# A change to a kernel

A Trainium2 kernel in raw Bass. Each change is traced through the code before it is run; then its result is given, and at the end why.

## The inputs

From the reference program:

~~~python
kernel_name = 'mk_perceiver_d2_seqx_r2_989c77'
~~~

The reference program's inputs, by name, type and shape:

~~~text
x: float32 [1, 512, 512]
ctx_1024: float32 [1, 8192, 512]
L0_xattn_W_Q: float32 [512, 512]
L0_xattn_b_Q: float32 [512]
L0_xattn_W_K: float32 [512, 512]
L0_xattn_b_K: float32 [512]
L0_xattn_W_V: float32 [512, 512]
L0_xattn_b_V: float32 [512]
L0_xattn_W_O: float32 [512, 512]
L0_xattn_b_O: float32 [512]
L0_attn_W_in: float32 [512, 512]
L0_attn_Kx: float32 [256, 1, 3]
L0_attn_Kz: float32 [256, 1, 3]
L0_attn_W_xproj: float32 [48, 256]
L0_attn_W_dt: float32 [256, 32]
L0_attn_b_dt: float32 [256]
L0_attn_A_log: float32 [256, 8]
L0_attn_D: float32 [256]
L0_attn_W_out: float32 [512, 512]
L0_ffn_wg: float32 [512, 8]
L0_ffn_W1: float32 [8, 512, 2048]
L0_ffn_b1: float32 [8, 2048]
L0_ffn_W2: float32 [8, 2048, 512]
L0_ffn_b2: float32 [8, 512]
L1_xattn_in_proj_weight: float32 [1536, 512]
L1_xattn_in_proj_bias: float32 [1536]
L1_xattn_out_w: float32 [512, 512]
L1_xattn_out_b: float32 [512]
L1_attn_Wq: float32 [512, 512]
L1_attn_Wk: float32 [512, 512]
L1_attn_Wv: float32 [512, 512]
L1_attn_Wb: float32 [512, 4]
L1_attn_conv_q: float32 [4, 512]
L1_attn_conv_k: float32 [4, 512]
L1_attn_conv_v: float32 [4, 512]
L1_attn_g_rms: float32 [128]
L1_attn_Wo: float32 [512, 512]
L1_attn_ln_g: float32 [512]
L1_attn_ln_b: float32 [512]
L1_ffn_router_w: float32 [8, 512]
L1_ffn_router_b: float32 [8]
L1_ffn_gate_w: float32 [8, 2048, 512]
L1_ffn_up_w: float32 [8, 2048, 512]
L1_ffn_down_w: float32 [8, 512, 2048]
~~~

## The kernel

This version passes the check below. Parts that the changes do not touch are left out, as marked.

~~~python
from contextlib import ExitStack
import concourse.bass as bass
from concourse import mybir
F32 = mybir.dt.float32
F32R = mybir.dt.float32r
I32 = mybir.dt.int32
U32 = mybir.dt.uint32
ALU = mybir.AluOpType
ACT = mybir.ActivationFunctionType
X = mybir.AxisListType.X
P = 128
TOK, D = 512, 512
TT, KD = TOK // P, D // P
# ... lines 14 to 16 left out
KT = KEYS // P
HEADS, DH = 16, 32
EPS = 1e-5
INNER, DSTATE, DTRANK = 256, 8, 32
DHEADS = 4
CONV = 4
EXPERTS, FF = 8, 2048
CAPACITY = int(TOK / EXPERTS * 1.25) + 1
# ... lines 25 to 31 stand in the diff
        self.sem, self.unit, self.total, self.base = sem, unit, 0, 0
    def up(self):
        self.total += self.unit
        return self.sem, self.unit
    def at(self, n):
        assert n > 0
        return self.sem, self.base + n * self.unit
    def all(self):
        assert self.total > 0
        return self.sem, self.total
class Core:
    def __init__(self, nc, ctx):
        self.nc, self.ctx = nc, ctx
        self.pe, self.act, self.dve, self.pool, self.sp = nc.tensor, nc.scalar, nc.vector, nc.gpsimd, nc.sync
        self.free, self.made = {1: [], 16: []}, 0
        self.psum = ctx.enter_context(nc.psum_tensor("psum", [P, 8, 512], F32))
        self.bank = [self.psum[:, b, :] for b in range(8)]
    def semaphore(self, stage, name, unit=1):
        if not self.free[unit]:
            self.made += 1
            self.free[unit].append(Signal(self.ctx.enter_context(self.nc.semaphore(f"{name}_{self.made}")), unit))
        s = self.free[unit].pop(0)
        s.base = s.total
        stage.callback(self.free[unit].append, s)
        return s
    def signals(self, stage, names):
# ... lines 58 to 63 stand in the diff
        self.nc.all_engine_barrier()
    def sb(self, stack, name, shape, dtype=F32):
        return stack.enter_context(self.nc.sbuf_tensor(name, shape, dtype))
def product(pe, out, lhs, rhs, start, stop):
    pe.matmul(out, lhs[0], rhs[0], start=start, stop=False)
    pe.matmul(out, lhs[0], rhs[1], start=False, stop=False)
    return pe.matmul(out, lhs[1], rhs[0], start=False, stop=stop)
class ProjectContext:
    ORDER = (("k", 0), ("v", 0), ("k", 1), ("v", 1))
    def __init__(self, c, A, S, x, const):
        self.c, self.A, self.S, self.x, self.const = c, A, S, x, const
    def run(self):
        c = self.c
        with ExitStack() as st:
            self.raw = c.sb(st, "w_raw", [P, 2, KD, D])
            self.w = {n: [c.sb(st, f"w{n}_{part}", [P, 2, KD, D], F32R) for part in ("high", "low")] for n in "kv"}
            self.bk = c.sb(st, "bk", [P, 2, KD])
            self.bv = c.sb(st, "bv", [P, 2, D])
            self.cx = c.sb(st, "cx", [P, KD, CHUNK])
            self.cparts = c.sb(st, "cparts", [P, 2, 2, KD, CHUNK], F32R)
            self.kparts = c.sb(st, "kparts", [P, 4, 2, CHUNK], F32R)
            self.vrow = c.sb(st, "vrow", [P, 2, HEADS, CHUNK // P, DH])
            self.w_high, self.w_low, self.ctx_high, self.ctx_low = c.signals(st, "w_high w_low ctx_high ctx_low")
            self.k_made, self.v_made, self.k_high, self.k_low, self.v_added = c.signals(st, "k_made v_made k_high k_low v_added")
            self.w_in = c.landings(st, "w_in_0 w_in_1 w_in_2 w_in_3")
            self.ctx_in, self.bias_in, self.x_in = c.landings(st, "ctx_in bias_in x_in")
            self.k_out = c.landings(st, "k_out_0 k_out_1 k_out_2 k_out_3")
            self.v_out = c.landings(st, "v_out_0 v_out_1")
            self.loads_and_stores(c.sp)
            self.products(c.pe)
            self.highs_and_key_stores(c.act)
            self.lows_and_values(c.dve)
            self.context_lows(c.pool)
            for s in (self.x_in, *self.k_out, *self.v_out):
                c.sp.wait_ge(*s.all())
            c.barrier()
    def loads_and_stores(self, sp):
        A, S = self.A, self.S
        def load_chunk(n):
            if n:
                sp.wait_ge(*self.ctx_low.at(n))
            sp.dma_start(self.cx[:], A["ctx"][n * P:(n + 1) * P, :].rearrange("p (k n) -> p k n", k=KD)).then_inc(*self.ctx_in.up())
        load_chunk(0)
        for i, (n, l) in enumerate(self.ORDER):
            if i > 1:
                sp.wait_ge(*self.w_low.at(i - 1))
            sp.dma_start(self.raw[:, i % 2], A["w" + n][l]).then_inc(*self.w_in[i].up())
            if i == 1:
                for layer in range(2):
                    sp.dma_start(self.bk[:, layer], A["bk"][layer]).then_inc(*self.bias_in.up())
                    sp.dma_start(self.bv[:, layer], A["bv"][layer].partition_broadcast(P)).then_inc(*self.bias_in.up())
        sp.dma_start(self.const[:], A["constants"]).then_inc(*self.x_in.up())
        sp.dma_start(self.x[:], A["x"].rearrange("(t p) d -> p t d", p=P)).then_inc(*self.x_in.up())
        for n in range(NCHUNK):
            for l in range(2):
                if l == 1 and n + 1 < NCHUNK:
                    load_chunk(n + 1)
                sp.wait_ge(*self.v_added.at((2 * n + l + 1) * 4))
                sp.dma_start(
                    S["v"][l].rearrange("h p t d -> p h (t d)")[:, :, n * (CHUNK // P) * DH:(n + 1) * (CHUNK // P) * DH],
                    self.vrow[:, l].rearrange("p h t d -> p h (t d)")).then_inc(*self.v_out[l].up())
    def products(self, pe):
        w, cparts, bank = self.w, self.cparts, self.c.bank
# ... lines 127 to 146 left out
    def highs_and_key_stores(self, act):
# ... lines 148 to 158 left out
        for n in range(NCHUNK):
            for l in range(2):
                for b in range(KD):
# ... lines 162 to 165 left out
                    act.activation(self.kparts[:, b, 0, :], self.c.bank[b], ACT.Identity, bias=self.bk[:, l, b:b + 1]).then_inc(*self.k_high.up())
                    act.wait_ge(*self.k_high.at(step))
                    act.wait_ge(*self.k_low.at(step))
                    for part in range(2):
                        act.dma_start(self.S["k"][l, part, b * P:(b + 1) * P, n * CHUNK:(n + 1) * CHUNK], self.kparts[:, b, part, :].bitcast(F32)).then_inc(*self.k_out[b].up())
            if n + 1 < NCHUNK:
                split_chunk(n + 1)
    def lows_and_values(self, dve):
        for i, (n, l) in enumerate(self.ORDER):
            dve.wait_ge(*self.w_high.at(i + 1))
            dve.tensor_tensor(self.w[n][1][:, l], self.raw[:, i % 2], self.w[n][0][:, l].bitcast(F32), ALU.subtract).then_inc(*self.w_low.up())
        dve.wait_ge(*self.bias_in.at(4))
# ... lines 178 to 191 left out
class Normalize:
    def __init__(self, c, st, x, name):
        self.c, self.x = c, x
        self.rows = c.sb(st, name + "_rows", [P, TT, D])
        self.cols = c.sb(st, name + "_cols", [P, KD, TOK])
        self.stats = c.sb(st, name + "_stats", [P, TT, 6])
        self.mv = c.sb(st, name + "_mv", [P, TT, 2])
        self.std = c.sb(st, name + "_std", [P, TT, 2])
        self.stat, self.root, self.row, self.turned, self.col = c.signals(st, f"{name}_stat {name}_root {name}_row {name}_turned {name}_col")
# ... lines 201 to 227 left out
        last = pe.matmul(bank, w[:, k, b * P:(b + 1) * P], xt[:, k, :], start=k == 0, stop=k == KD - 1)
    return last
class CrossAttention:
    KROWS = 3 * DH + 1
    QUADS, PARTS = KT // 4, 4
# ... lines 233 to 236 left out
    FIRST_BANK, OUT_BANK, SUM_BANK = 3, 6, 7
    def __init__(self, c, A, S, x, l):
        self.c, self.A, self.S, self.x, self.l = c, A, S, x, l
# ... lines 240 to 249 left out
    def run(self):
# ... lines 251 to 298 left out
        for at, which in ((0, 0), (1, 1), (2, 0)):
# ... lines 300 to 304 left out
        for at, which in ((0, 0), (1, 0), (2, 1)):
# ... lines 306 to 333 left out
    def loads(self, sp):
# ... lines 335 to 353 left out
    def on_pe(self, pe):
        c, ks, qs, vs, pt, bank = self.c, self.ks, self.qs, self.vs, self.pt, self.c.bank
# ... lines 356 to 398 left out
        def head(h):
            has_next = h + 1 < HEADS
            tiles = list(range(KT)) if has_next else []
# ... lines 402 to 427 left out
            for quad in range(2, self.QUADS):
                by_pool = quad - 1 in self.pool_quads(h)
# ... lines 430 to 483 left out
    def on_dve(self, dve):
        bank = self.c.bank
# ... lines 486 to 518 left out
        for h in range(HEADS):
            done, has_next = 0, h + 1 < HEADS
            for quad in range(self.QUADS):
                upto = KT if quad == self.QUADS - 3 else min(KT, done + self.first_tiles(quad))
# ... lines 523 to 543 left out
    def on_pool(self, pool):
        pt, step = self.pt, 0
        for h in range(HEADS):
            for quad in self.pool_quads(h):
                pool.wait_ge(*self.exp.at(h * KT + 4 * quad + 4))
                tiles = [4 * quad + j for j in range(4)]
# ... lines 550 to 560 left out
class SelectiveScan:
    CB, TAPS, RING = INNER // P, 3, 3
    STEPS = DSTATE * CB
    def __init__(self, c, A, x):
        self.c, self.A, self.x = c, A, x
    def run(self):
# ... lines 567 to 603 left out
    def loads(self, sp):
        sp.dma_start(self.chan[:], self.A["chan"]).then_inc(*self.chan_in.up())
        sp.dma_start(self.w_x[:], self.A["w_xproj"]).then_inc(*self.chan_in.up())
        sp.dma_start(self.w_in[:], self.A["w_in"]).then_inc(*self.w_in_in.up())
        sp.dma_start(self.w_dt[:], self.A["w_dt"]).then_inc(*self.w_dt_in.up())
        sp.dma_start(self.w_out[:], self.A["w_out"]).then_inc(*self.w_out_in.up())
    def on_pe(self, pe):
        c, CB, bank = self.c, self.CB, self.c.bank
# ... lines 612 to 655 left out
    def on_act(self, act):
        c, CB, bank = self.c, self.CB, self.c.bank
        self.norm.on_act(act)
        def silu(b):
# ... lines 660 to 694 left out
        c, CB, bank, chan = self.c, self.CB, self.c.bank, self.chan
# ... lines 696 to 738 left out
    def on_pool(self, pool):
# ... lines 740 to 759 left out
class Router:
    def __init__(self, c, st, l, norm, wr, br):
        n = f"route{l}_"
        self.c, self.norm, self.wr, self.br = c, norm, wr, br
        self.logits = c.sb(st, n + "logits", [P, TT, EXPERTS])
        self.best = c.sb(st, n + "best", [P, TT, 8])
        self.index = c.sb(st, n + "index", [P, TT, 8], U32)
        self.indexf = c.sb(st, n + "indexf", [P, TT, 8])
        self.hot = c.sb(st, n + "hot", [P, TT, 2, EXPERTS])
        self.rank = c.sb(st, f"rank{l}", [P, TT, EXPERTS])
        self.count = c.sb(st, f"count{l}", [P, EXPERTS])
        self.scored, self.logit, self.top, self.indexed, self.hot_made = c.signals(st, f"{n}scored {n}logit {n}top {n}indexed {n}hot")
        self.chosen_made, self.counted, self.rank_made = c.signals(st, f"{n}chosen {n}counted {n}rank")
# ... lines 773 to 785 left out
    def best_on_dve(self, dve):
# ... lines 787 to 797 left out
        for t in range(TT):
            for j in range(2):
                dve.tensor_scalar(self.hot[:, t, j, :], self.c.iota[:, 0:EXPERTS], self.indexf[:, t, j:j + 1], None, ALU.is_equal).then_inc(*self.hot_made.up())
        dve.wait_ge(*self.hot_made.at(2 * TT))
    def ranks_on_dve(self, dve):
        dve.wait_ge(*self.counted.at(1))
        dve.tensor_copy(self.count[:], self.c.bank[6][:, 0:EXPERTS]).then_inc(*self.rank_made.up())
# ... lines 805 to 818 stand in the diff
            n = f"moe{l}_"
            self.wr = c.sb(st, f"wr{l}", [P, KD, EXPERTS])
            self.br = c.sb(st, f"br{l}", [P, TT, EXPERTS])
# ... lines 822 to 827 stand in the diff
                self.tile_of = c.sb(st, "tile_of", [P, 4, EXPERTS])
                self.owner = c.sb(st, "owner", [1, TILES1, EXPERTS])
                self.ownerf = c.sb(st, "ownerf", [1, TILES1])
# ... lines 831 to 858 stand in the diff
                self.plan_on_pe(c.pe, self.router.hot[:, :, 0, :])
                self.plan_top1_on_act(c.act)
            else:
                c.sp.dma_start(self.wr[:], self.A["moe1_router"]).then_inc(*self.router_in.up())
                for t in range(TT):
                    c.sp.dma_start(self.br[:, t, :], self.A["moe1_router_b"].partition_broadcast(P)).then_inc(*self.router_in.up())
# ... lines 865 to 875 stand in the diff
        self.norm.on_pe(pe)
        self.router.scores_on_pe(pe)
        pe.wait_ge(*(self.router.chosen_made.at(1) if self.two else self.router.hot_made.at(2 * TT)))
# ... lines 879 to 883 left out
    def plan_top2_on_act(self, act):
        self.norm.on_act(act)
        act.wait_ge(*self.plan.at(1))
        act.activation(self.small[:, 0, :], self.small[:, 0, :], ACT.Exp).then_inc(*self.exped.up())
# ... lines 888 to 893 stand in the diff
        router.ranks_on_dve(dve)
        for t in range(TT):
            dve.tensor_scalar(prod[:, t, :], router.logits[:, t, :], router.best[:, t, 0:1], None, ALU.subtract).then_inc(*plan.up())
        total, weight, r, e, valid, slot = (self.small[:, k, :] for k in range(6))
# ... lines 898 to 905 left out
        dve.tensor_tensor(prod[:], hot, self.c.iota[:, None, 0:EXPERTS].to_broadcast([P, TT, EXPERTS]), ALU.mult).then_inc(*plan.up())
        dve.wait_ge(*plan.at(TT + 5))
        dve.tensor_reduce(e, prod[:], X, ALU.add).then_inc(*plan.up())
        dve.tensor_scalar(valid, r, float(CAPACITY), None, ALU.is_le).then_inc(*plan.up())
# ... lines 910 to 920 stand in the diff
        self.norm.on_dve(dve)
        router.best_on_dve(dve)
        dve.tensor_tensor(self.chosen[:], router.hot[:, :, 0, :], router.hot[:, :, 1, :], ALU.add).then_inc(*router.chosen_made.up())
        router.ranks_on_dve(dve)
        d, w1, w2, slot1, slot2 = (self.small[:, k, :] for k in range(5))
# ... lines 926 to 932 left out
        need, end, start, _ = (self.tile_of[:, k, :] for k in range(4))
# ... lines 934 to 953 left out
        dve.tensor_tensor(self.owner[:], end[0:1, None, :].to_broadcast([1, TILES1, EXPERTS]),
                          c.iota[0:1, 0:TILES1, None].to_broadcast([1, TILES1, EXPERTS]), ALU.is_le).then_inc(*plan.up())
        dve.wait_ge(*plan.at(13 + TT))
        dve.tensor_reduce(self.ownerf[:], self.owner[:], X, ALU.add).then_inc(*plan.up())
        dve.wait_ge(*plan.at(14 + TT))
# ... lines 959 to 974 stand in the diff
                g = j * self.pieces + w
# ... lines 976 to 997 stand in the diff
            for i in range(JB):
# ... lines 999 to 1064 stand in the diff
            act.wait_ge(*self.raw_in[g % self.RAW].at(g // self.RAW + 1))
# ... lines 1066 to 1210 stand in the diff
    return bank.rearrange("p (h n) -> p h n", h=DHEADS)
def flat(a):
    return a.rearrange("p h n -> p (h n)")
class DeltaRule:
    STEPS = (LEVELS - 1) * TT
    def __init__(self, c, A, x):
        self.c, self.A, self.x = c, A, x
    def run(self):
# ... lines 1219 to 1273 left out
    def loads(self, sp):
        for to, n, landed in zip(self.w, "qkvo", self.w_in):
            sp.dma_start(to[:], self.A["d_w" + n]).then_inc(*landed.up())
        sp.dma_start(self.taps[:], self.A["d_taps"]).then_inc(*self.small_in.up())
        sp.dma_start(self.wb[:], self.A["d_wb"]).then_inc(*self.small_in.up())
        sp.dma_start(self.g_rms[:], self.A["d_rms"]).then_inc(*self.small_in.up())
        sp.dma_start(self.ln[:, 0, :], self.A["d_lng"].partition_broadcast(P)).then_inc(*self.small_in.up())
        sp.dma_start(self.ln[:, 1, :], self.A["d_lnb"].partition_broadcast(P)).then_inc(*self.small_in.up())
# ... lines 1282 to 1289 left out
    def features_on_pe(self, pe):
        bank, cols = self.c.bank, self.norm.cols
# ... lines 1292 to 1316 left out
    def features_on_act(self, act):
        bank = self.c.bank
        def silu(n):
# ... lines 1320 to 1336 left out
        bank, taps = self.c.bank, self.taps
# ... lines 1338 to 1375 left out
        c, bank = self.c, self.c.bank
# ... lines 1377 to 1433 left out
        bank = self.c.bank
# ... lines 1435 to 1445 left out
        c, bank = self.c, self.c.bank
# ... lines 1447 to 1491 left out
        bank = self.c.bank
# ... lines 1493 to 1515 left out
        bank = self.c.bank
# ... lines 1517 to 1526 left out
        bank = self.c.bank
# ... lines 1528 to 1549 left out
    def output_on_pe(self, pe):
        bank, cols = self.c.bank, self.norm.cols
# ... lines 1552 to 1599 left out
def perceiver(nc, A, out):
    with ExitStack() as ctx:
        c = Core(nc, ctx)
# ... lines 1603 to 1629 stand in the diff
    i, j = np.arange(P)[:, None], np.arange(P)[None, :]
    level = [(i // (2 << n) == j // (2 << n)) & ((i >> n) % 2 == 1) & ((j >> n) % 2 == 0) for n in range(LEVELS)]
    parts = {
# ... lines 1633 to 1638 stand in the diff
def arrange(np, x, ctx_1024, **w):
    def rows(a, k=None):
# ... lines 1641 to 1650 left out
    A = {
# ... lines 1652 to 1696 left out
~~~

## The check

Each version is built for the chip and then run in the instruction-level simulator with its race detector on. The run must end, and the outputs must be finite and agree with the reference within bounds. A version can fail by a data race, a semaphore race, a deadlock, NaN or inf, wrong values, a read of memory that it has not written, or a refusal by the build. The simulator fills memory that was never written with NaN and refuses most reads of bytes that still belong to an earlier tile.

## Change 1, to the kernel above

~~~diff
--- before.py
+++ after.py
@@ -25,7 +25,7 @@
 FT = FF // P
 FB = FF // 512
 LEVELS = 7
-BY_POOL_0, BY_POOL_1 = (5,), (8, 10)
+BY_POOL_0, BY_POOL_1 = (1, 4, 7), (1, 4, 7, 10)
 TILES1 = (2 * TOK + EXPERTS * (P - 1)) // P
 class Signal:
     def __init__(self, sem, unit):
@@ -58,6 +58,8 @@
         return [self.semaphore(stage, n) for n in names.split()]
     def landings(self, stage, names):
         return [self.semaphore(stage, n, 16) for n in names.split()]
+    def pool_landings(self, names):
+        return [Signal(self.ctx.enter_context(self.nc.semaphore(f"{n}_{self.made}_pool")), 16) for n in names.split()]
     def barrier(self):
         for engine in (self.pe, self.act, self.dve, self.pool, self.sp):
             engine.drain()
@@ -805,14 +807,15 @@
         dve.tensor_copy(self.rank[:], self.c.bank[5][:, 0:TT * EXPERTS].rearrange("p (t e) -> p t e", t=TT)).then_inc(*self.rank_made.up())
         dve.wait_ge(*self.rank_made.at(2))
 class Experts:
-    AHEAD, OUT_BANK, JB = 3, 2, FT // FB
-    def __init__(self, c, A, x, l):
-        self.c, self.A, self.x, self.l = c, A, x, l
+    AHEAD, RAW, CUT, JB = 3, 6, 4, FT // FB
+    TURN_BANK, X_BANK, OUT_BANK = 4, 6, 7
+    def __init__(self, c, A, S, x, l):
+        self.c, self.A, self.S, self.x, self.l = c, A, S, x, l
         self.two = l == 1
         self.tiles = TILES1 if self.two else EXPERTS
         self.pieces = (3 if self.two else 2) * FB
-        self.RAW, self.CUT = (6, 4) if self.two else (4, 4)
         self.by_pool = BY_POOL_1 if self.two else BY_POOL_0
+        self.choices = 2 if self.two else 1
     def run(self):
         c, l = self.c, self.l
         with ExitStack() as st:
@@ -822,6 +825,7 @@
             self.small = c.sb(st, f"small{l}", [P, 6, TT])
             self.prod = c.sb(st, f"prod{l}", [P, TT, EXPERTS])
             self.chosen = c.sb(st, f"chosen{l}", [P, TT, EXPERTS])
+            self.row_of = c.sb(st, f"row_of{l}", [P, self.choices, TT], U32)
             self.norm = Normalize(c, st, self.x, f"ln_m{l}")
             self.router = Router(c, st, l, self.norm, self.wr, self.br)
             if self.two:
@@ -831,28 +835,28 @@
                 self.owneri = c.sb(st, "owneri", [1, TILES1], I32)
             self.raw = c.sb(st, n + "raw", [P, self.RAW, KD, 512])
             self.cut = c.sb(st, n + "cut", [P, self.CUT, 2, KD, 512], F32R)
-            self.xparts = c.sb(st, n + "xparts", [P, 2, TT, D], F32R)
-            self.sel = c.sb(st, n + "sel", [P, TT, P], F32R)
-            self.selw = c.sb(st, n + "selw", [P, TT, P])
-            self.sel2 = c.sb(st, n + "sel2", [P, TT, P])
-            self.selwt = c.sb(st, n + "selwt", [P, TOK])
-            self.slots = c.sb(st, n + "slots", [P, P])
-            self.xg = c.sb(st, n + "xg", [P, 2, KD, P], F32R)
+            self.xrow = c.sb(st, n + "xrow", [P, 2, D])
+            self.xg = c.sb(st, n + "xg", [P, 2, 2, KD, P], F32R)
             self.h = c.sb(st, n + "h", [P, FF])
             self.ht = c.sb(st, n + "ht", [P, 2, FT, P], F32R)
-            self.yrow = c.sb(st, n + "yrow", [P, D])
+            self.yrow = c.sb(st, n + "yrow", [P, 2, D])
             if not self.two:
-                self.bias1 = c.sb(st, n + "bias1", [P, FT])
-                self.bias2 = c.sb(st, n + "bias2", [P, D])
+                self.bias1 = c.sb(st, n + "bias1", [P, EXPERTS, FT])
+                self.bias2 = c.sb(st, n + "bias2", [P, 2, D])
                 self.act_out = c.sb(st, n + "act_out", [P, 2, self.JB, P])
-                self.bias_in, = c.landings(st, "expert_bias_in")
+                self.nothing = c.sb(st, n + "nothing", [P, D])
+                self.bias1_in, self.spare_out = c.landings(st, "bias1_in spare_out")
+                self.bias2_in = c.landings(st, "bias2_in_0 bias2_in_1")
             self.router_in, = c.landings(st, "router_in")
+            self.x_sent, *self.y_back = c.pool_landings("x_sent y_back_0 y_back_1 y_back_2 y_back_3")
             self.raw_in = c.landings(st, " ".join(f"raw_in_{r}" for r in range(self.RAW)))
-            self.zeroed, self.plan, self.exped, self.slot_made = c.signals(st, "zeroed plan exped slot_made")
-            self.xn_high, self.xn_low, self.high, self.low_dve, self.low_pool = c.signals(st, "xn_high xn_low piece_high piece_low_dve piece_low_pool")
-            self.slots_set, self.hot, self.gathered, self.xg_copied = c.signals(st, "slots_set slot_hot gathered xg_copied")
+            self.xrow_in = c.landings(st, "xrow_in_0 xrow_in_1")
+            self.y_out = c.landings(st, "y_out_0 y_out_1")
+            self.zeroed, self.plan, self.exped, self.slot_made, self.rows_known = c.signals(st, "zeroed plan exped slot_made rows_known")
+            self.high, self.low_dve, self.low_pool = c.signals(st, "piece_high piece_low_dve piece_low_pool")
+            self.x_turned, self.xg_high, self.xg_low = c.signals(st, "x_turned xg_high xg_low")
             self.used, self.silu, self.h_done, self.h_turned, self.gelu, self.ht_high, self.ht_low = c.signals(st, "piece_used silu_done h_done h_turned gelu_done ht_high ht_low")
-            self.y_done, self.w_turned, self.w_copied, self.scattered, self.x_added = c.signals(st, "y_done weights_turned weights_copied scattered x_added")
+            self.y_done, self.x_added = c.signals(st, "y_done x_added")
             if not self.two:
                 c.sp.dma_start(self.wr[:], self.A["moe0_router"]).then_inc(*self.router_in.up())
                 self.plan_top1_on_dve(c.dve)
@@ -865,11 +869,11 @@
                 self.plan_top2_on_dve(c.dve)
                 self.plan_on_pe(c.pe, self.chosen)
                 self.plan_top2_on_act(c.act)
-            self.loads(c.sp)
+            self.loads_and_stores(c.sp)
+            self.on_pool(c.pool)
             self.on_pe(c.pe)
             self.on_act(c.act)
             self.on_dve(c.dve)
-            self.on_pool(c.pool)
             c.barrier()
     def plan_on_pe(self, pe, chosen):
         pe.wait_ge(*self.router_in.all())
@@ -888,6 +892,7 @@
     def plan_top1_on_dve(self, dve):
         router, prod, hot, plan = self.router, self.prod, self.router.hot[:, :, 0, :], self.plan
         dve.memset(self.br[:], 0.0).then_inc(*self.zeroed.up())
+        dve.memset(self.nothing[:], 0.0).then_inc(*self.zeroed.up())
         self.norm.on_dve(dve)
         dve.wait_ge(*self.zeroed.at(1))
         router.best_on_dve(dve)
@@ -910,11 +915,14 @@
         dve.wait_ge(*plan.at(TT + 7))
         dve.scalar_tensor_tensor(slot, e, float(P), r, ALU.mult, ALU.add).then_inc(*plan.up())
         dve.wait_ge(*plan.at(TT + 8))
+        dve.scalar_tensor_tensor(slot, slot, -1.0, self.c.spare[:], ALU.add, ALU.subtract).then_inc(*plan.up())
+        dve.wait_ge(*plan.at(TT + 9))
         dve.tensor_tensor(slot, slot, valid, ALU.mult).then_inc(*plan.up())
-        dve.wait_ge(*plan.at(TT + 9))
-        dve.tensor_scalar(slot, slot, -1.0, None, ALU.add).then_inc(*plan.up())
         dve.wait_ge(*plan.at(TT + 10))
-        self.pos, self.gate = [slot], [weight]
+        dve.tensor_tensor(slot, slot, self.c.spare[:], ALU.add).then_inc(*plan.up())
+        dve.wait_ge(*plan.at(TT + 11))
+        dve.tensor_copy(self.row_of[:, 0, :], slot).then_inc(*self.rows_known.up())
+        self.gate = [weight]
     def plan_top2_on_dve(self, dve):
         c, router, prod, plan = self.c, self.router, self.prod, self.plan
         dve.wait_ge(*self.router_in.all())
@@ -959,16 +967,22 @@
         dve.tensor_scalar(self.ownerf[:], self.ownerf[:], float(EXPERTS - 1), None, ALU.min).then_inc(*plan.up())
         dve.wait_ge(*plan.at(15 + TT))
         dve.tensor_copy(self.owneri[:], self.ownerf[:]).then_inc(*self.slot_made.up())
-        dve.wait_ge(*self.slot_made.at(1))
-        self.pos, self.gate = [slot1, slot2], [w1, w2]
+        dve.tensor_copy(self.row_of[:, 0, :], slot1).then_inc(*self.rows_known.up())
+        dve.tensor_copy(self.row_of[:, 1, :], slot2).then_inc(*self.rows_known.up())
+        self.gate = [w1, w2]
     def low_done(self, g):
         by_pool = g % self.pieces in self.by_pool
         nth = sum((v % self.pieces in self.by_pool) == by_pool for v in range(g + 1))
         return (self.low_pool if by_pool else self.low_dve).at(nth)
-    def loads(self, sp):
-        n = f"moe{self.l}_w"
+    def loads_and_stores(self, sp):
+        n, xs, ys = f"moe{self.l}_w", self.S["x_slots"], self.S["y_slots"]
+        def store(j):
+            sp.wait_ge(*self.y_done.at(j + 1))
+            sp.dma_start(ys[j * P:(j + 1) * P, :], self.yrow[:, j % 2, :]).then_inc(*self.y_out[j % 2].up())
         if self.two:
             sp.wait_ge(*self.slot_made.at(1))
+        else:
+            sp.dma_start(self.bias1[:], self.A["moe0_b1"].rearrange("(e p) f -> p e f", p=P)).then_inc(*self.bias1_in.up())
         for j in range(self.tiles):
             expert = sp.value_load(self.owneri[0:1, j:j + 1], min_val=0, max_val=EXPERTS - 1) if self.two else j
             for w in range(self.pieces):
@@ -976,22 +990,54 @@
                 if g >= self.RAW:
                     sp.wait_ge(*self.low_done(g - self.RAW))
                 sp.dma_start(self.raw[:, g % self.RAW], self.A[n][bass.ds((expert * self.pieces + w) * P, P), :].rearrange("p (k n) -> p k n", k=KD)).then_inc(*self.raw_in[g % self.RAW].up())
+                if w == (5 if j == 0 else 0):
+                    if j == 0:
+                        if not self.two:
+                            sp.wait_ge(*self.zeroed.at(2))
+                            for t in range(TT):
+                                sp.dma_start(ys[(EXPERTS + t) * P:(EXPERTS + t + 1) * P, :], self.nothing[:]).then_inc(*self.spare_out.up())
+                        sp.wait_ge(*self.x_sent.at(TT * self.choices))
+                    if j > 1:
+                        sp.wait_ge(*self.x_turned.at(j - 1))
+                    sp.dma_start(self.xrow[:, j % 2, :], xs[j * P:(j + 1) * P, :]).then_inc(*self.xrow_in[j % 2].up())
+                    if not self.two:
+                        if j > 1:
+                            sp.wait_ge(*self.y_done.at(j - 1))
+                        sp.dma_start(self.bias2[:, j % 2, :], self.A["moe0_b2"][j * P:(j + 1) * P, :]).then_inc(*self.bias2_in[j % 2].up())
+                if j and w == self.pieces - 3:
+                    store(j - 1)
+        store(self.tiles - 1)
+    def on_pool(self, pool):
+        pool.wait_ge(*self.norm.row.at(TT))
+        pool.wait_ge(*self.rows_known.at(self.choices))
+        for n in range(self.choices):
+            for t in range(TT):
+                pool.indirect_dma_start(self.S["x_slots"], bass.IndirectOffsetOnAxis(ap=self.row_of[:, n, t:t + 1], axis=0), self.norm.rows[:, t, :], None).then_inc(*self.x_sent.up())
+        for g in range(self.tiles * self.pieces):
+            if g % self.pieces in self.by_pool:
+                pool.wait_ge(*self.high.at(g + 1))
+                pool.tensor_tensor(self.cut[:, g % self.CUT, 1], self.raw[:, g % self.RAW], self.cut[:, g % self.CUT, 0].bitcast(F32), ALU.subtract).then_inc(*self.low_pool.up())
+        for s in self.y_out if self.two else (*self.y_out, self.spare_out):
+            pool.wait_ge(*s.all())
+        pool.wait_ge(*self.x_turned.at(self.tiles))
+        for t in range(TT):
+            for n in range(self.choices):
+                pool.indirect_dma_start(self.back(t, n), None, self.S["y_slots"], bass.IndirectOffsetOnAxis(ap=self.row_of[:, n, t:t + 1], axis=0)).then_inc(*self.y_back[t].up())
+    def back(self, t, n):
+        return (self.norm.rows[:, t, :], self.norm.cols[:, t, :])[n]
     def on_pe(self, pe):
-        c, bank, xg, ht, cut, JB = self.c, self.c.bank, self.xg, self.ht, self.cut, self.JB
-        def gather(j):
-            pe.wait_ge(*self.hot.at((j + 1) * TT * (5 if self.two else 2)))
+        c, bank, ht, cut, JB = self.c, self.c.bank, self.ht, self.cut, self.JB
+        def turn_x(j):
+            pe.wait_ge(*self.xrow_in[j % 2].at(j // 2 + 1))
             if j:
-                pe.wait_ge(*self.x_added.at(TT * j - 1))
-                pe.wait_ge(*self.w_copied.at(j))
-            for part in range(2):
-                for k in range(KD):
-                    for t in range(TT):
-                        last = pe.matmul(bank[6 + part][:, k * P:(k + 1) * P], self.xparts[:, part, t, k * P:(k + 1) * P], self.sel[:, t, :], start=t == 0, stop=t == TT - 1)
-            last.then_inc(*self.gathered.up())
-        def into_hidden(g, to):
+                pe.wait_ge(*self.xg_low.at(j))
+            for k in range(KD):
+                last = pe.transpose(bank[self.X_BANK][:, k * P:(k + 1) * P], self.xrow[:, j % 2, k * P:(k + 1) * P], c.ident[:])
+            last.then_inc(*self.x_turned.up())
+        def into_hidden(j, g, to):
             pe.wait_ge(*self.low_done(g))
             for k in range(KD):
-                last = product(pe, to, [xg[:, part, k, :] for part in range(2)], [cut[:, g % self.CUT, part, k, :] for part in range(2)], k == 0, k == KD - 1)
+                last = product(pe, to, [self.xg[:, j % 2, part, k, :] for part in range(2)], [cut[:, g % self.CUT, part, k, :] for part in range(2)], k == 0, k == KD - 1)
             last.then_inc(*self.used.up())
         def out_of_hidden(g, db):
             pe.wait_ge(*self.low_done(g))
@@ -999,66 +1045,43 @@
                 f = db * JB + i
                 last = product(pe, bank[self.OUT_BANK], [ht[:, part, f, :] for part in range(2)], [cut[:, g % self.CUT, part, i, :] for part in range(2)], f == 0, f == FT - 1)
             last.then_inc(*self.used.up())
-        def scatter(j, t):
-            pe.matmul(bank[6 + t % 2], self.selwt[:, t * P:(t + 1) * P], self.yrow[:], start=True, stop=True).then_inc(*self.scattered.up())
         def turn_hidden(j, fb):
             pe.wait_ge(*self.h_done.at(FB * j + fb + 1))
             if fb >= 2:
                 pe.wait_ge(*self.ht_low.at(FB * j + fb - 1))
             for i in range(JB):
-                last = pe.transpose(bank[4 + fb % 2][:, i * P:(i + 1) * P], self.h[:, (fb * JB + i) * P:(fb * JB + i + 1) * P], c.ident[:])
+                last = pe.transpose(bank[self.TURN_BANK + fb % 2][:, i * P:(i + 1) * P], self.h[:, (fb * JB + i) * P:(fb * JB + i + 1) * P], c.ident[:])
             last.then_inc(*self.h_turned.up())
-        def turn_weights(j):
-            pe.wait_ge(*self.x_added.at(TT * (j + 1)))
-            for t in range(TT):
-                last = pe.transpose(bank[7][:, t * P:(t + 1) * P], self.selw[:, t, :], c.ident[:])
-            last.then_inc(*self.w_turned.up())
         def tile(j):
             g, per = j * self.pieces, self.pieces // FB - 1
-            pe.wait_ge(*self.xg_copied.at(2 * (j + 1)))
+            pe.wait_ge(*self.xg_low.at(j + 1))
             for fb in range(FB):
-                if fb >= 2:
-                    pe.wait_ge(*self.h_done.at(FB * j + fb - 1))
-                into_hidden(g + per * fb, bank[2 * (fb % 2)])
-                if fb == 2:
-                    turn_weights(j)
                 if self.two:
-                    into_hidden(g + per * fb + 1, bank[2 * (fb % 2) + 1])
-                if fb == 0:
-                    if j:
-                        pe.wait_ge(*self.y_done.at(j))
-                    else:
-                        pe.wait_ge(*self.zeroed.at(2 if self.two else 3))
-                    scatter(j - 1, 0)
-                    scatter(j - 1, 1)
+                    if fb >= 2:
+                        pe.wait_ge(*self.h_done.at(FB * j + fb - 1))
+                    into_hidden(j, g + 2 * fb, bank[2 * (fb % 2)])
+                    into_hidden(j, g + 2 * fb + 1, bank[2 * (fb % 2) + 1])
                 else:
+                    into_hidden(j, g + fb, bank[fb])
+                if fb:
                     turn_hidden(j, fb - 1)
-                if fb == 1:
-                    for t in range(2, TT):
-                        pe.wait_ge(*self.x_added.at(TT * j + t - 1))
-                        scatter(j - 1, t)
             if j + 1 < self.tiles:
-                gather(j + 1)
-            pe.wait_ge(*self.h_done.at(FB * (j + 1)))
+                turn_x(j + 1)
+            if j:
+                pe.wait_ge(*self.y_done.at(j))
             for db in range(FB):
-                pe.wait_ge(*self.ht_low.at(FB * j + db + 1))
+                if db + 1 < FB:
+                    pe.wait_ge(*self.ht_low.at(FB * j + db + 1))
+                else:
+                    pe.wait_ge(*self.ht_low.at(FB * (j + 1)))
                 out_of_hidden(g + self.pieces - FB + db, db)
                 if db == 0:
                     turn_hidden(j, FB - 1)
-        pe.wait_ge(*self.xn_low.at(1))
-        gather(0)
+        turn_x(0)
         for j in range(self.tiles):
             tile(j)
-        pe.wait_ge(*self.y_done.at(self.tiles))
-        pe.wait_ge(*self.w_copied.at(self.tiles))
-        for t in range(TT):
-            if t >= 2:
-                pe.wait_ge(*self.x_added.at(TT * self.tiles + t - 1))
-            scatter(self.tiles - 1, t)
     def on_act(self, act):
         bank, JB, last_piece = self.c.bank, self.JB, self.tiles * self.pieces
-        act.wait_ge(*self.norm.row.at(TT))
-        act.copy(self.xparts[:, 0], self.norm.rows[:]).then_inc(*self.xn_high.up())
         def high(g):
             if g >= last_piece:
                 return
@@ -1066,145 +1089,102 @@
             if g >= self.CUT:
                 act.wait_ge(*self.used.at(g - self.CUT + 1))
             act.copy(self.cut[:, g % self.CUT, 0], self.raw[:, g % self.RAW]).then_inc(*self.high.up())
-        def copy_gathered(j):
-            act.wait_ge(*self.gathered.at(j + 1))
-            for part in range(2):
-                act.copy(self.xg[:, part], bank[6 + part].rearrange("p (k n) -> p k n", k=KD)).then_inc(*self.xg_copied.up())
+        def x_high(j):
+            act.wait_ge(*self.x_turned.at(j + 1))
+            act.copy(self.xg[:, j % 2, 0], bank[self.X_BANK].rearrange("p (k n) -> p k n", k=KD)).then_inc(*self.xg_high.up())
         def leave_hidden(j, fb):
-            b, part = bank[2 * (fb % 2)], self.h[:, fb * 512:(fb + 1) * 512]
             if self.two:
                 act.wait_ge(*self.used.at(j * self.pieces + 2 * fb + 1))
-                act.activation(part, b, ACT.Silu).then_inc(*self.silu.up())
-            else:
-                act.wait_ge(*self.used.at(j * self.pieces + fb + 1))
-                act.copy(part, b).then_inc(*self.h_done.up())
-        def load_biases(j):
-            if j:
-                act.wait_ge(*self.y_done.at(j))
-            act.dma_start(self.bias1[:], self.A["moe0_b1"][j * P:(j + 1) * P, :]).then_inc(*self.bias_in.up())
-            act.dma_start(self.bias2[:], self.A["moe0_b2"][j * P:(j + 1) * P, :]).then_inc(*self.bias_in.up())
+                act.activation(self.h[:, fb * 512:(fb + 1) * 512], bank[2 * (fb % 2)], ACT.Silu).then_inc(*self.silu.up())
         def leave_turned(j, fb):
-            b, to = bank[4 + fb % 2], self.ht[:, 0, fb * JB:(fb + 1) * JB, :]
+            b = bank[self.TURN_BANK + fb % 2]
             act.wait_ge(*self.h_turned.at(FB * j + fb + 1))
             if self.two:
-                act.copy(to, b.rearrange("p (j n) -> p j n", j=JB)).then_inc(*self.ht_high.up())
+                act.copy(self.ht[:, 0, fb * JB:(fb + 1) * JB, :], b.rearrange("p (j n) -> p j n", j=JB)).then_inc(*self.ht_high.up())
                 return
-            if fb == 0:
-                act.wait_ge(*self.bias_in.at(2 * (j + 1)))
+            if FB * j + fb >= 2:
+                act.wait_ge(*self.ht_low.at(FB * j + fb - 1))
             for i in range(JB):
-                act.activation(self.act_out[:, fb % 2, i, :], b[:, i * P:(i + 1) * P], ACT.Gelu, bias=self.bias1[:, fb * JB + i:fb * JB + i + 1]).then_inc(*self.gelu.up())
-            act.wait_ge(*self.gelu.at((FB * j + fb + 1) * JB))
-            act.copy(to, self.act_out[:, fb % 2]).then_inc(*self.ht_high.up())
-        def copy_weights(j):
-            act.wait_ge(*self.w_turned.at(j + 1))
-            act.copy(self.selwt[:], bank[7]).then_inc(*self.w_copied.up())
+                act.activation(self.act_out[:, fb % 2, i, :], b[:, i * P:(i + 1) * P], ACT.Gelu, bias=self.bias1[:, j, fb * JB + i:fb * JB + i + 1]).then_inc(*self.gelu.up())
+        if not self.two:
+            act.wait_ge(*self.bias1_in.at(1))
         for g in range(self.AHEAD):
             high(g)
-        copy_gathered(0)
+        x_high(0)
         for j in range(self.tiles):
             g, per = j * self.pieces + self.AHEAD, self.pieces // FB - 1
             for fb in range(FB):
-                high(g + per * fb)
-                if fb == 2 and self.two:
-                    copy_weights(j)
-                if self.two:
-                    high(g + per * fb + 1)
+                for i in range(per):
+                    high(g + per * fb + i)
                 leave_hidden(j, fb)
-                if fb == 2 and not self.two:
-                    copy_weights(j)
-                if fb == 0 and not self.two:
-                    load_biases(j)
                 if fb:
                     leave_turned(j, fb - 1)
             if j + 1 < self.tiles:
-                copy_gathered(j + 1)
+                x_high(j + 1)
             for db in range(FB):
                 high(g + self.pieces - FB + db)
                 if db == 0:
                     leave_turned(j, FB - 1)
     def on_dve(self, dve):
-        bank, JB, slots, last_piece = self.c.bank, self.JB, self.slots, self.tiles * self.pieces
-        dve.wait_ge(*self.xn_high.at(1))
-        dve.tensor_tensor(self.xparts[:, 1], self.norm.rows[:], self.xparts[:, 0].bitcast(F32), ALU.subtract).then_inc(*self.xn_low.up())
-        dve.tensor_copy(slots[:], self.c.iota[:]).then_inc(*self.slots_set.up())
-        dve.memset(self.selwt[:], 0.0).then_inc(*self.zeroed.up())
-        dve.memset(self.yrow[:], 0.0).then_inc(*self.zeroed.up())
-        dve.wait_ge(*self.slots_set.at(1))
+        bank, JB, last_piece = self.c.bank, self.JB, self.tiles * self.pieces
         def low(g):
             if g >= last_piece or g % self.pieces in self.by_pool:
                 return
             dve.wait_ge(*self.high.at(g + 1))
             dve.tensor_tensor(self.cut[:, g % self.CUT, 1], self.raw[:, g % self.RAW], self.cut[:, g % self.CUT, 0].bitcast(F32), ALU.subtract).then_inc(*self.low_dve.up())
-        def select(j, t):
-            pos, gate, made = self.pos, self.gate, (j * TT + t) * (5 if self.two else 2)
-            dve.tensor_scalar(self.sel[:, t, :], slots[:], pos[0][:, t:t + 1], None, ALU.is_equal).then_inc(*self.hot.up())
-            dve.tensor_scalar(self.selw[:, t, :], slots[:], pos[0][:, t:t + 1], gate[0][:, t:t + 1], ALU.is_equal, ALU.mult).then_inc(*self.hot.up())
-            if self.two:
-                dve.tensor_scalar(self.sel2[:, t, :], slots[:], pos[1][:, t:t + 1], gate[1][:, t:t + 1], ALU.is_equal, ALU.mult).then_inc(*self.hot.up())
-                dve.wait_ge(*self.hot.at(made + 1))
-                dve.scalar_tensor_tensor(self.sel[:, t, :], slots[:], pos[1][:, t:t + 1], self.sel[:, t, :].bitcast(F32), ALU.is_equal, ALU.add).then_inc(*self.hot.up())
-                dve.wait_ge(*self.hot.at(made + 3))
-                dve.tensor_tensor(self.selw[:, t, :], self.selw[:, t, :], self.sel2[:, t, :], ALU.add).then_inc(*self.hot.up())
-        def next_tile(j):
-            dve.wait_ge(*self.w_turned.at(j))
-            dve.wait_ge(*self.hot.at(j * TT * (5 if self.two else 2)))
-            dve.tensor_scalar(slots[:], slots[:], float(P), None, ALU.add).then_inc(*self.slots_set.up())
-            dve.wait_ge(*self.slots_set.at(j + 1))
-            for t in range(TT):
-                select(j, t)
+        def x_low(j):
+            dve.wait_ge(*self.xg_high.at(j + 1))
+            dve.tensor_tensor(self.xg[:, j % 2, 1], bank[self.X_BANK].rearrange("p (k n) -> p k n", k=KD), self.xg[:, j % 2, 0].bitcast(F32), ALU.subtract).then_inc(*self.xg_low.up())
         def leave_hidden(j, fb):
             part = self.h[:, fb * 512:(fb + 1) * 512]
-            dve.wait_ge(*self.silu.at(FB * j + fb + 1))
-            dve.wait_ge(*self.used.at(j * self.pieces + 2 * fb + 2))
-            dve.tensor_tensor(part, part, bank[2 * (fb % 2) + 1], ALU.mult).then_inc(*self.h_done.up())
+            if self.two:
+                dve.wait_ge(*self.silu.at(FB * j + fb + 1))
+                dve.wait_ge(*self.used.at(j * self.pieces + 2 * fb + 2))
+                dve.tensor_tensor(part, part, bank[2 * (fb % 2) + 1], ALU.mult).then_inc(*self.h_done.up())
+            else:
+                dve.wait_ge(*self.used.at(j * self.pieces + fb + 1))
+                dve.tensor_copy(part, bank[fb]).then_inc(*self.h_done.up())
         def leave_turned(j, fb):
             high, to = self.ht[:, 0, fb * JB:(fb + 1) * JB, :], self.ht[:, 1, fb * JB:(fb + 1) * JB, :]
-            source = bank[4 + fb % 2].rearrange("p (j n) -> p j n", j=JB) if self.two else self.act_out[:, fb % 2]
+            if self.two:
+                source = bank[self.TURN_BANK + fb % 2].rearrange("p (j n) -> p j n", j=JB)
+            else:
+                source = self.act_out[:, fb % 2]
+                dve.wait_ge(*self.gelu.at((FB * j + fb + 1) * JB))
+                dve.tensor_copy(high, source).then_inc(*self.ht_high.up())
             dve.wait_ge(*self.ht_high.at(FB * j + fb + 1))
             dve.tensor_tensor(to, source, high.bitcast(F32), ALU.subtract).then_inc(*self.ht_low.up())
-        def add_to_x(j, t):
-            dve.wait_ge(*self.scattered.at(TT * j + t + 1))
-            dve.tensor_tensor(self.x[:, t, :], bank[6 + t % 2], self.x[:, t, :], ALU.add).then_inc(*self.x_added.up())
-        for t in range(TT):
-            select(0, t)
         for g in range(self.AHEAD):
             low(g)
+        x_low(0)
         for j in range(self.tiles):
             g, per = j * self.pieces + self.AHEAD, self.pieces // FB - 1
             for fb in range(FB):
-                low(g + per * fb)
-                if fb == 2 and self.two and j + 1 < self.tiles:
-                    next_tile(j + 1)
-                if self.two:
-                    low(g + per * fb + 1)
-                    leave_hidden(j, fb)
-                if fb == 2 and not self.two and j + 1 < self.tiles:
-                    next_tile(j + 1)
-                if fb == 0:
-                    add_to_x(j, 0)
-                    add_to_x(j, 1)
-                else:
+                for i in range(per):
+                    low(g + per * fb + i)
+                leave_hidden(j, fb)
+                if fb:
                     leave_turned(j, fb - 1)
-                if fb == 1:
-                    add_to_x(j, 2)
-                    add_to_x(j, 3)
+            if j + 1 < self.tiles:
+                x_low(j + 1)
             for db in range(FB):
                 low(g + self.pieces - FB + db)
                 if db == 0:
                     leave_turned(j, FB - 1)
+            if j > 1:
+                dve.wait_ge(*self.y_out[j % 2].at(j // 2))
             dve.wait_ge(*self.used.at((j + 1) * self.pieces))
             if self.two:
-                dve.tensor_copy(self.yrow[:], bank[self.OUT_BANK]).then_inc(*self.y_done.up())
+                dve.tensor_copy(self.yrow[:, j % 2, :], bank[self.OUT_BANK]).then_inc(*self.y_done.up())
             else:
-                dve.wait_ge(*self.bias_in.at(2 * (j + 1)))
-                dve.tensor_tensor(self.yrow[:], bank[self.OUT_BANK], self.bias2[:], ALU.add).then_inc(*self.y_done.up())
-        for t in range(TT):
-            add_to_x(self.tiles, t)
-    def on_pool(self, pool):
-        for g in range(self.tiles * self.pieces):
-            if g % self.pieces in self.by_pool:
-                pool.wait_ge(*self.high.at(g + 1))
-                pool.tensor_tensor(self.cut[:, g % self.CUT, 1], self.raw[:, g % self.RAW], self.cut[:, g % self.CUT, 0].bitcast(F32), ALU.subtract).then_inc(*self.low_pool.up())
+                dve.wait_ge(*self.bias2_in[j % 2].at(j // 2 + 1))
+                dve.tensor_tensor(self.yrow[:, j % 2, :], bank[self.OUT_BANK], self.bias2[:, j % 2, :], ALU.add).then_inc(*self.y_done.up())
+        for t in range(TT):
+            dve.wait_ge(*self.y_back[t].at(self.choices))
+            for n in range(self.choices):
+                if n:
+                    dve.wait_ge(*self.x_added.at(t * self.choices + n))
+                dve.scalar_tensor_tensor(self.x[:, t, :], self.back(t, n), self.gate[n][:, t:t + 1], self.x[:, t, :], ALU.mult, ALU.add).then_inc(*self.x_added.up())
 def over_heads(mask):
     return mask[:, None, :].to_broadcast([P, DHEADS, P])
 def heads_of(bank):
@@ -1603,27 +1583,29 @@
         scratch = {
             "k": nc.dram_tensor("k_parts", [2, 2, D, KEYS], F32, kind="Internal").ap(),
             "v": nc.dram_tensor("v_heads", [2, HEADS, P, KT, DH], F32, kind="Internal").ap(),
+            "x_slots": nc.dram_tensor("x_slots", [TILES1 * P, D], F32, kind="Internal").ap(),
+            "y_slots": nc.dram_tensor("y_slots", [TILES1 * P, D], F32, kind="Internal").ap(),
             "q": nc.dram_tensor("q_parts", [2, 2, D, TOK], F32, kind="Internal").ap(),
         }
         x = c.sb(ctx, "x_rows", [P, TT, D])
         const = c.sb(ctx, "constants", [P, CONST_COLS])
-        c.ident, c.ones, c.iota, c.upto, c.lower, c.level0, c.fold, c.pick = (
-            const[:, CONST_AT[n][0]:CONST_AT[n][1]] for n in ("ident", "ones", "iota", "upto", "lower", "level0", "fold", "pick"))
+        c.ident, c.ones, c.iota, c.upto, c.lower, c.level0, c.fold, c.pick, c.spare = (
+            const[:, CONST_AT[n][0]:CONST_AT[n][1]] for n in ("ident", "ones", "iota", "upto", "lower", "level0", "fold", "pick", "spare"))
         c.level_t = [const[:, CONST_AT["level_t"][0] + k * P:CONST_AT["level_t"][0] + (k + 1) * P] for k in range(LEVELS)]
         ProjectContext(c, A, scratch, x, const).run()
         CrossAttention(c, A, scratch, x, 0).run()
         SelectiveScan(c, A, x).run()
-        Experts(c, A, x, 0).run()
+        Experts(c, A, scratch, x, 0).run()
         CrossAttention(c, A, scratch, x, 1).run()
         DeltaRule(c, A, x).run()
-        Experts(c, A, x, 1).run()
+        Experts(c, A, scratch, x, 1).run()
         with ExitStack() as st:
             stored, = c.landings(st, "stored")
             nc.sync.dma_start(out.rearrange("(t p) d -> p t d", p=P), x[:]).then_inc(*stored.up())
             nc.sync.wait_ge(*stored.all())
 CONST_AT, CONST_COLS = {}, 0
 for _name, _cols in (("ident", P), ("ones", P), ("iota", P), ("upto", P), ("lower", P), ("level0", P),
-                     ("level_t", LEVELS * P), ("fold", DH), ("pick", DSTATE * P)):
+                     ("level_t", LEVELS * P), ("fold", DH), ("pick", DSTATE * P), ("spare", TT)):
     CONST_AT[_name] = (CONST_COLS, CONST_COLS + _cols)
     CONST_COLS += _cols
 def constants(np):
@@ -1633,6 +1615,7 @@
         "ident": i == j, "ones": i + j >= 0, "iota": j + 0 * i, "upto": i <= j, "lower": i > j, "level0": level[0],
         "level_t": np.concatenate([m.T for m in level], 1),
         "fold": i % DH == j[:, :DH],
+        "spare": (EXPERTS + j[:, :TT]) * P + i,
         "pick": np.concatenate([(i == s) & (j >= 0) for s in range(DSTATE)], 1),
     }
     return np.concatenate([parts[n].astype(np.float32) for n in CONST_AT], 1)
~~~

### Trace

1. The diff, in order.
- Pool sets become (1,4,7) and (1,4,7,10). `pool_landings` adds fresh semaphores.
- Experts: RAW 6, CUT 4, banks TURN 4/5, X 6, OUT 7. Selection matrices are removed; `row_of`, `xrow`, doubled `xg`, `yrow` and `bias2`, all-expert `bias1`, and `nothing` are added.
- Queue emission order changes. The top-1 plan gets spare rows, and row indices become U32.
- SP loads `xrow` and stores `y_slots`. Pool scatters `x_slots` and gathers `y_slots`.
- PE, ACT and DVE loops are rewritten; `x` is updated only at the end.
- Two DRAM scratches and the constant `spare` are added.

2. Shapes. TILES1 = 2040 // 128 = 15, so each scratch has 1920 rows. Layer 0 uses 8 tiles plus spare rows (8+t)·128+p, at most 1535. `spare` broadcasts (1,4) with (128,1) to [128,4]. All values are exact in fp32.

3. Plan counts. After plan.at(TT+8), subtracting 1 and `spare` is TT+9, the multiply by `valid` is TT+10, and adding `spare` is TT+11. Each is waited for before its reader. A valid token gets e·128+r−1; a dropped one gets a unique spare row. Within one scatter no row repeats. For top-2, the old code compared the same slots with a zero-based iota, so they are already row numbers; the lines that make them are left out.

4. Space, layer 0, is it near the limit? raw 48, cut 64, xrow 4, xg 8, h 8, ht 16, yrow 4, bias1 0.5, bias2 4, act_out 4, nothing 2 KiB give 162.5. Norm rows and cols add 16, x 8, constants 2724·4 = 10.6. That is about 197 KiB plus small tables, against about 208 usable. Layer 1 loses xparts and the selectors. It fits.

5. Scatter. Pool waits `norm.row.at(TT)` and `rows_known.at(choices)`, then issues 4 or 8 DMAs on `x_sent`. SP waits `x_sent.at(TT * self.choices)`, the full total, so sharing one semaphore leaves no ambiguous partial count. These semaphores start at zero and have base 0. Could the names repeat in layer 1? After them layer 0 still asks for raw_in (6), xrow_in, y_out and many unit-1 signals, so `made` very likely grows; the earlier stages' counts are left out.

6. SP per-slot reuse. xrow j waits x_turned.at(j−1), the turn of tile j−2. For j=2 that is 1; for j=7 it is 6. bias2 j waits y_done.at(j−1), the end of tile j−2. Store j−1 waits y_done.at(j). DVE writes yrow j after y_out[j%2].at(j//2): j=2 needs 1 (store 0), j=7 needs 3 (store 5). At most one DMA per semaphore is in flight in each of these. raw piece g waits low_done(g−6), which follows high.

7. Can startup deadlock? SP issues pieces 0 to 5 with no wait but layer 1's `slot_made.at(1)`, then waits for the scatter, which needs only DVE and Pool planning. ACT high 0..2 needs raw 0..2, then x_high(0). PE turn_x(0) needs xrow 0. SP next waits low_done(0), already possible. No cycle.

8. Middle tile. In layer 0, turn_x(j+1) needs xrow j+1, loaded after piece 8j+8, which needs low 8j+2, and after store j−1. ACT has made highs through 8j+6 before x_high(j+1), so it is reachable. In layer 1 piece 12j+12 needs low 12j+6; ACT and DVE reach 12j+10 in their fb loops. PE then waits y_done.at(j), whose DVE instruction stands before tile j. DVE there needs y_out of tile j−3, which SP issued during tile j−2. The last tile calls no turn_x, and SP ends with the last store after y_done. No cycle appears.

9. PSUM. Layer 0 bank fb is refilled for tile j+1 after PE waited h_done of tile j in turn_hidden. Layer 1 waits for fb ≥ 2, and for fb 0 and 1 of the next tile through turn_hidden(j,3). Turn banks 4/5: fb ≥ 2 waits ht_low two back; the next tile follows all four ht_low waits. Bank 6: turn_x(j) waits xg_low.at(j), and x_low follows x_high. Bank 7 waits y_done.at(j). Rank copies from 5 and 6 precede `rows_known`, hence turn_x(0).

10. SBUF reuse. xg[(j+1)%2] is written after x_turned j+2, later in PE's program order than tile j−1's matmuls; the Trainium skill's TensorE page states that MATMULs complete in program order. The same order covers h and ht. act_out waits ht_low two back. In layer 0 DVE makes `ht_high` itself and waits for it before subtracting. All new VectorE and ScalarE operands are legal, and Pool touches only SBUF and DRAM.

11. Who writes all 128 rows of each x_slots tile? Layer 0 scatters 512 rows, yet SP reads 1024. At least 512 are never written, so NaN certainly enters xrow. Does it reach a token? In `pe.transpose` a bad slot becomes a bad column; with plain arithmetic NaN·0 would poison the whole column set, while a transposing move keeps it in its slot. The skill's TensorE page calls this a MATMUL with transpose_mode on, and its PSUM page says transposes write the input dtype uncast, which suits a move. The products take xg and ht as stationary operands, so a slot stays an output row. Bias and Gelu are per element. Bad rows end in y_slots rows that no token's index names. Containment therefore rests on transpose behaving as a move, and on the simulator accepting the DMA that carries the fill.

12. Gather. Pool waits every y_out, spare_out and x_turned.at(tiles). The spare rows come from `nothing` after zeroed.at(2), so a dropped token adds weight·0, finite. norm.rows is overwritten after the x_sent wait, via xrow and x_turned; cols was consumed by the router. DVE waits y_back[t].at(choices), a full count, and x_added between the two adds into one x tile. `.all()` is taken after SP's emission, so its totals are complete. Closed.

13. Weighing. No ordering fault, cycle or space fault was found. The riskiest new access is the read of unfilled x_slots rows; what confines it is the row independence of every step plus `row_of` naming only filled or zeroed rows. Should it fail, NaN or an unwritten read would be met first, in layer 0 tile 0. The forecast is a pass, with that reservation.

Verdict before the run: it passes the check (chance of passing: 66 in 100).

### Result

The version produced NaN or inf.

~~~text
NonfiniteError: x_slots has 48128 nan elements, 73.4375%
~~~

## Trying a fix

Step 11 found it. 48128 elements are 94 rows of 512, 73.4375% of one 128-row `x_slots` tile. The printed `xrow` load reads such tiles. All 15 need zeros before the scatter; `y_slots` tiles 12 to 14, inside the gather's source, get the same fill.

~~~diff
--- before.py
+++ after.py
@@ -983,4 +983,9 @@
             sp.wait_ge(*self.slot_made.at(1))
         else:
+            sp.wait_ge(*self.zeroed.at(2))
+            for t in range(TILES1):
+                sp.dma_start(xs[t * P:(t + 1) * P, :], self.nothing[:]).then_inc(*self.spare_out.up())
+            for t in range(EXPERTS, TILES1):
+                sp.dma_start(ys[t * P:(t + 1) * P, :], self.nothing[:]).then_inc(*self.spare_out.up())
             sp.dma_start(self.bias1[:], self.A["moe0_b1"].rearrange("(e p) f -> p e f", p=P)).then_inc(*self.bias1_in.up())
         for j in range(self.tiles):
@@ -993,8 +998,4 @@
                 if w == (5 if j == 0 else 0):
                     if j == 0:
-                        if not self.two:
-                            sp.wait_ge(*self.zeroed.at(2))
-                            for t in range(TT):
-                                sp.dma_start(ys[(EXPERTS + t) * P:(EXPERTS + t + 1) * P, :], self.nothing[:]).then_inc(*self.spare_out.up())
                         sp.wait_ge(*self.x_sent.at(TT * self.choices))
                     if j > 1:
@@ -1011,4 +1012,6 @@
         pool.wait_ge(*self.norm.row.at(TT))
         pool.wait_ge(*self.rows_known.at(self.choices))
+        if not self.two:
+            pool.wait_ge(*self.spare_out.all())
         for n in range(self.choices):
             for t in range(TT):
~~~

Pool waits for the full count of 22 fills, 15 and 7, before its first scatter, so every later `xrow` load reads finite rows; layer 1 inherits finite rows from layer 0. SP's early wait needs only two DVE memsets ahead of the norm, so no cycle arises, and no memory or semaphore is added. The remaining risk is a fault further on that the stop hid, such as a race between the unwaited scatters or in the rewritten loops. Chance of passing: 76 in 100.

The patched version passed the check.

The pass confirms that zeros in `x_slots` ahead of the scatter remove the NaN read. It does not show that the `y_slots` fill of tiles 12 to 14 was needed, since no run tested it alone, and the patched version was not run on a chip. The patch cures the fault. It also orders more than the fault needs: SP issues its first piece loads after the fills, and the scatter waits for seven `y_slots` stores whose data it does not use.

## Why change 1 failed

The deciding rule is the check's: memory never written is NaN, and the run shows that the source of a plain DMA is tested for it, whether or not a token names the row. Before the change a matmul over the fully written `xparts` filled every slot.

For a chip the case is not settled here. The Trainium skill's page on TensorE gives transpose as `in.T @ identity`. By plain arithmetic a NaN leftover in one slot would reach the columns of all slots, while finite leftovers would add only zeros to them. No run tried whether the transpose mode keeps a NaN in its own column.

The trace in hindsight. Step 11 found the right bytes: "At least 512 are never written, so NaN certainly enters xrow". It then argued that no token would receive them. It made the simulator's acceptance of that DMA a condition, and step 13 called the read the riskiest access, yet the forecast still leaned to a pass, although the check lists NaN and a read of unwritten memory among its failures. The printed `CAPACITY`, int(512 / 8 * 1.25) + 1 = 81, shows it for every tile: a layer 0 expert fills at most 81 of its 128 rows. The claim that a transpose confines bad slots leaned on the name of the transpose mode and on a sentence about output dtype, and neither establishes it.

Step 12 closed the gather early. Its source is all 1920 rows of `y_slots`, of which layer 0 of the failing version writes 8 + 4 tiles, 1536 rows. No index names the other 384, and whether the check would have objected to them was not run.

Step 7 said that the scatter "needs only DVE and Pool planning". `ranks_on_dve` waits for `counted` and copies from banks 5 and 6, and `plan_on_pe` is part of the plan, so PE is needed too. That planning is emitted before the expert loops, so the slip does not bear on this failure.

To carry over. When a change routes rows through a new DRAM scratch by indirect scatter and reads it back in whole tiles, compare rows written with rows in each source access. A NaN in the source of a plain DMA fails this check even if no later index uses that row.
